# A change to a kernel

A Trainium2 kernel in raw Bass. Each change is traced through the code before it is run; then its result is given, and at the end why.

## The inputs

From the reference program:

~~~python
kernel_name = 'mk_recurrent_d1_jaxref_r4_1a1044'
_drawn_inputs = setup_inputs
def setup_inputs(seed: int=0):
    np.random.seed(seed)
    _w = jnp.asarray
    def _L0_attn_setup():
        import jax, jax.numpy as jnp
        import numpy as np
        BASE_THETA = 0.5
        K_DOP = 0.2
        K_NOR = 0.15
        K_SERO = 0.1
        DIM = 256
        key = jax.random.key(seed)
        ks = jax.random.split(key, 9)
        scale = 1.0 / np.sqrt(DIM)
        x = jax.random.normal(ks[0], (2, 512, DIM), dtype=jnp.float32)
        Wq = jax.random.normal(ks[1], (DIM, DIM), dtype=jnp.float32) * scale
        bq = jnp.zeros((DIM,), dtype=jnp.float32)
        Wk = jax.random.normal(ks[2], (DIM, DIM), dtype=jnp.float32) * scale
        bk = jnp.zeros((DIM,), dtype=jnp.float32)
        Wv = jax.random.normal(ks[3], (DIM, DIM), dtype=jnp.float32) * scale
        bv = jnp.zeros((DIM,), dtype=jnp.float32)
        Wo = jax.random.normal(ks[4], (DIM, DIM), dtype=jnp.float32) * scale
        bo = jnp.zeros((DIM,), dtype=jnp.float32)
        return {'x': x, 'Wq': Wq, 'bq': bq, 'Wk': Wk, 'bk': bk, 'Wv': Wv, 'bv': bv, 'Wo': Wo, 'bo': bo}
    _L0_attn_in = _L0_attn_setup()
    def _L0_ffn_setup():
        import jax, jax.numpy as jnp
        import numpy as np
        B, S, D, E, H = (4, 512, 256, 8, 1024)
        key = jax.random.key(seed)
        ks = jax.random.split(key, 7)
        scale_d = 1.0 / np.sqrt(D)
        scale_h = 1.0 / np.sqrt(H)
        return {'x': jax.random.normal(ks[0], (B, S, D), dtype=jnp.float32), 'Wr': jax.random.uniform(ks[1], (D, E), jnp.float32, -scale_d, scale_d), 'br': jnp.zeros((E,), jnp.float32), 'W1': jax.random.uniform(ks[2], (E, D, H), jnp.float32, -scale_d, scale_d), 'b1': jax.random.uniform(ks[3], (E, H), jnp.float32, -scale_d, scale_d), 'W2': jax.random.uniform(ks[4], (E, H, D), jnp.float32, -scale_h, scale_h), 'b2': jax.random.uniform(ks[5], (E, D), jnp.float32, -scale_h, scale_h)}
    _L0_ffn_in = _L0_ffn_setup()
    _d = {'L0_attn_x': _L0_attn_in['x'], 'L0_attn_Wq': _L0_attn_in['Wq'], 'L0_attn_bq': _L0_attn_in['bq'], 'L0_attn_Wk': _L0_attn_in['Wk'], 'L0_attn_bk': _L0_attn_in['bk'], 'L0_attn_Wv': _L0_attn_in['Wv'], 'L0_attn_bv': _L0_attn_in['bv'], 'L0_attn_Wo': _L0_attn_in['Wo'], 'L0_attn_bo': _L0_attn_in['bo'], 'L0_ffn_Wr': _L0_ffn_in['Wr'], 'L0_ffn_br': _L0_ffn_in['br'], 'L0_ffn_W1': _L0_ffn_in['W1'], 'L0_ffn_b1': _L0_ffn_in['b1'], 'L0_ffn_W2': _L0_ffn_in['W2'], 'L0_ffn_b2': _L0_ffn_in['b2']}
    _x0 = _d['L0_attn_x']
    _d['L0_attn_x'] = jax.random.normal(jax.random.fold_in(jax.random.key(seed), 1), (4, 1024, 256), dtype=_x0.dtype)
    del _x0
    return _d
def setup_inputs(seed=0):
    import zlib
    import numpy as np
    out = dict(_drawn_inputs(seed))
    spreads = {'L0_attn_bq': (0.0, 0.8),
     'L0_attn_bk': (0.0, 0.8),
     'L0_attn_bv': (0.0, 0.8),
     'L0_attn_bo': (0.0, 0.8),
     'L0_ffn_br': (0.0, 0.612)}
    factors = {'L0_attn_Wq': 4.104,
     'L0_attn_Wk': 3.927,
     'L0_attn_Wv': 3.808,
     'L0_attn_Wo': 3.193,
     'L0_ffn_Wr': 3.069,
     'L0_ffn_W1': 3.018,
     'L0_ffn_b1': 8.0,
     'L0_ffn_W2': 2.841,
     'L0_ffn_b2': 8.0}
    for name, (base, spread) in spreads.items():
        noise = np.random.default_rng([zlib.crc32(name.encode()), seed]).standard_normal(out[name].shape)
        drawn = base * np.exp(spread * noise) if base else spread * noise
        out[name] = jnp.asarray(drawn.astype(out[name].dtype))
    for name, factor in factors.items():
        out[name] = (out[name] * factor).astype(out[name].dtype)
    return out
~~~

## The kernel

This version passes the check below. Parts that the changes do not touch are left out, as marked.

~~~python
from contextlib import ExitStack
import concourse.bass as bass
from concourse import mybir
P = 128
F32 = mybir.dt.float32
F32R = mybir.dt.float32r
I32 = mybir.dt.int32
ALU = mybir.AluOpType
ACT = mybir.ActivationFunctionType
X = mybir.AxisListType.X
LN_EPS = 1e-5
BASE_THETA, K_SIGMOID, K_TANH, K_RELU = 0.5, 0.2, 0.15, 0.1
def block_attention_moe(nc, x, Wq, bq, Wk, bk, Wv, bv, Wo, bo, Wr, br, W1, b1, W2, b2, out):
    B, S, D = x.shape
    E, _, H = W1.shape
    DC = D // P
    HC = H // P
    TPB = S // P
    NT = B * TPB
    UNIT = 2 * P
    MAX_UNITS = NT // 2 + E - 1
    HALF = S // 2
# ... lines 23 to 26 left out
    PAD = 48
# ... lines 28 to 36 left out
    with ExitStack() as ctx:
        def sb(name, shape, dt=F32):
            return ctx.enter_context(nc.sbuf_tensor(name, shape, dt))
        def sem(name):
            return ctx.enter_context(nc.semaphore(name))
        def view(stack, name, shape, dt=F32):
            return stack.enter_context(nc.sbuf_tensor(name, shape, dt))
        ps = ctx.enter_context(nc.psum_tensor("ps", [P, 8, 512], F32))
        ident = sb("ident", [P, P])
        before = sb("before", [P, P])
        before_r, ones_r = sb("before_r", [P, P], F32R), sb("ones_r", [P, P], F32R)
        ones = sb("ones", [P, P])
        zeros = sb("zeros", [P, 1])
        warm = sb("warm", [P, 4])
# ... lines 51 to 57 stand in the diff
        attn_const = sb("attn_const", [P, D])
        M_hi, M_lo = sb("M_hi", [P, DC, D], F32R), sb("M_lo", [P, DC, D], F32R)
        G_hi, G_lo = sb("G_hi", [P, DC, D], F32R), sb("G_lo", [P, DC, D], F32R)
        R_parts = sb("R_parts", [P, DC, PAD], F32R)
        small_w = sb("small_w", [P, DC, PAD])
# ... lines 63 to 70 left out
        xnT_hi, xnT_lo = [sb("xnT_hi", [P, DC, S], F32R)], [sb("xnT_lo", [P, DC, S], F32R)]
# ... lines 72 to 87 left out
        with ExitStack() as second:
            for kept, name in ((xnT_hi, "xnT_hi_2"), (xnT_lo, "xnT_lo_2"), (u_hi, "u_hi_2"), (u_lo, "u_lo_2")):
                kept.append(view(second, name, [P, DC, S], F32R))
# ... lines 91 to 95 left out
        with ExitStack() as ends:
            g_tile, x_tile = view(ends, "g_tile", [P, RING, D]), view(ends, "x_tile", [P, RING, D])
        w1_raw_odd, w2_raw_odd = sb("w1_raw_odd", [P, DC, H]), sb("w2_raw_odd", [P, HC, D])
# ... lines 99 to 107 stand in the diff
            hidT_h, hidT_l = view(experts, "hidT_h", [P, HC, UNIT], F32R), view(experts, "hidT_l", [P, HC, UNIT], F32R)
        theta = sb("theta", [P, 2, S])
        tanh_s, relu_s = sb("tanh_s", [P, S]), sb("relu_s", [P, S])
        pT_hi = [sb(f"pT_hi{i}", [P, TPB, P], F32R) for i in range(2)]
        pT_lo = [sb(f"pT_lo{i}", [P, TPB, P], F32R) for i in range(2)]
        with ExitStack() as late:
            half_s = view(late, "half_s", [P, 2, D])
        with ExitStack() as moe_rows:
            y_sb, g_sb = view(moe_rows, "y_sb", [P, 2, D]), view(moe_rows, "g_sb", [P, 2, D])
            row = view(moe_rows, "row", [P, 2, D])
# ... lines 118 to 129 left out
        column_i, column, lane = sb("column_i", [P, NT], I32), sb("column", [P, NT]), sb("lane", [P, NT])
        x0_in = [sem("x0_in0"), sem("x0_in1")]
        x_in = [None] + [sem(f"x_in{b}") for b in range(1, B)]
        small_in, wqk_in, wo_in, wv_in, router_in = (sem("small_in"), sem("wqk_in"), sem("wo_in"), sem("wv_in"),
                                                     sem("router_in"))
# ... lines 135 to 145 stand in the diff
        var_ready, std_ready, scales_ready = sem("var_ready"), sem("std_ready"), sem("scales_ready")
        xn_act, xn_dve, xn_pool = sem("xn_act"), sem("xn_dve"), sem("xn_pool")
        lnT_done, lnT_hi, lnT_lo = sem("lnT_done"), sem("lnT_hi"), sem("lnT_lo")
# ... lines 149 to 166 left out
        u_done, u_high, u_ready = sem("u_done"), sem("u_high"), sem("u_ready")
# ... lines 168 to 178 left out
        chunked = lambda w: w.rearrange("(c p) n -> p c n", p=P)
        pair_of = lambda bank: bank.rearrange("p (i d) -> p i d", d=D)
        blocks_of = lambda bank: bank.rearrange("p (c n) -> p c n", n=P)
# ... lines 182 to 188 stand in the diff
        V_BANKS = [[0, 1, 2, 3], [4, 5, 4, 5], [7, 7, 7, 7], [7, 7, 7, 7]]
        def u_job(b, q):
            if b == 0:
                return q % 2, q // 2, U_BANKS[b][q]
            return q // 2, q % 2, U_BANKS[b][q]
# ... lines 194 to 231 left out
        def _(sp):
            def load_x(first, count, done):
                sp.dma_start(xn_all[:, first:first + count, :],
# ... lines 235 to 243 stand in the diff
                sp.dma_start(raw_of(e)[0][:, :, :], W1[e].rearrange("(c p) n -> p c n", p=P)
                             ).then_inc(w1_in[place_of(e)], 16)
            def load_w2(e):
# ... lines 247 to 251 left out
            def store_xn(b):
                sp.dma_start(xn_rows[b * S:(b + 1) * S, :].rearrange("(i p) d -> p i d", p=P),
                             xn_all[:, b * TPB:(b + 1) * TPB, :]).then_inc(xn_out, 16)
# ... lines 255 to 262 stand in the diff
                sp.wait_ge(xn_pool, i + 3)
                store_xn(b)
                if i < 2:
# ... lines 266 to 271 left out
            def load_b2(e):
                sp.dma_start(b2_all[e % 2][:, :], b2[e:e + 1, :].to_broadcast([P, D])).then_inc(b2_in, 16)
            def load_turned(b):
                sp.wait_ge(lnT_lo, 4 + DC * (b - 1))
# ... lines 276 to 328 left out
        def _(pool):
# ... lines 330 to 347 left out
            def normalize(tiles):
                for i in tiles:
                    last = nc.gpsimd.tensor_scalar(xn_all[:, i, :], xn_all[:, i, :], rstd[:, i:i + 1],
                                                   shift[:, i:i + 1], ALU.mult, ALU.add)
                last.then_inc(xn_pool, 1)
# ... lines 353 to 358 left out
            def low_w2(e):
                for i, piece in enumerate(halves(w2_hi[0])):
                    pool.wait_ge(w2_high, e * 2 + i + 1)
                    nc.gpsimd.tensor_tensor(w2_lo[e % 2][:, piece, :], raw_of(e)[1][:, piece, :],
                                            w2_hi[e % 2][:, piece, :].bitcast(F32), ALU.subtract
                                            ).then_inc(w2_split, 1)
            pool.wait_ge(scales_ready, 1)
            normalize(range(3, 4))
            pool.wait_ge(scales_ready, 2)
# ... lines 368 to 373 stand in the diff
            low_w1(0)
            low_w2(0)
            pool.wait_ge(masks_ready, 6)
# ... lines 377 to 379 left out
            for q in range(4):
                for i in range(q * TPB, (q + 1) * TPB):
                    last = nc.gpsimd.tensor_scalar(token_at[:, i, :], column_id[:, :], column[:, i:i + 1],
                                                   token_id[:, i:i + 1], ALU.is_equal, ALU.mult)
# ... lines 384 to 405 left out
            for p, n in enumerate(COMBINED):
# ... lines 407 to 418 left out
                nc.gpsimd.tensor_tensor(g_tile[:, spot, :], half, g_tile[:, spot, :], ALU.mult).then_inc(scaled, 1)
                pool.wait_ge(scaled, p + 1)
                pool.wait_ge(xt_in[spot], turn * 16)
                nc.gpsimd.tensor_tensor(g_tile[:, spot, :], g_tile[:, spot, :], x_tile[:, spot, :], ALU.add
# ... lines 423 to 428 stand in the diff
            act.dma_start(wo_raw[:, :, :], chunked(Wo)).then_inc(wo_in, 16)
# ... lines 430 to 436 stand in the diff
                act.wait_ge(var_ready, group + 1)
                nc.scalar.activation(std[:, tiles], std[:, tiles], ACT.Sqrt).then_inc(std_ready, 1)
            def normalize(tiles):
                for i in tiles:
# ... lines 441 to 448 stand in the diff
                    act.wait_ge(kept_out, 16)
                    act.wait_ge(logits_done, 3)
                kept = passing_xT if i < 2 else own_xT
                nc.scalar.activation(kept[:, q % 2, (q // 2) * HALF:(q // 2 + 1) * HALF], ps[:, TURN_BANKS[q], :],
                                     ACT.Copy).then_inc(turned_kept, 1)
            def high_u(b, q):
                act.wait_ge(u_done, b * 4 + q + 1)
                m, h, bank = u_job(b, q)
                nc.scalar.activation(u_hi[place_of_batch(b)][:, m, h * HALF:(h + 1) * HALF], ps[:, bank, :], ACT.Identity,
                                     bias=r_col[:, m:m + 1]).then_inc(u_high, 1)
# ... lines 459 to 462 left out
            def high_xT(b, chunks=range(DC)):
# ... lines 464 to 471 left out
                for k in chunks:
                    nc.scalar.activation(xnT_hi[place_of_batch(b)][:, k, :], own_xT[:, k, :], ACT.Copy
                                         ).then_inc(lnT_hi, 1)
            def high_w1(landed, par, raw, pieces):
                act.wait_ge(landed[0], landed[1] * 16)
                for cols in HIDDEN_HALVES[pieces]:
                    nc.scalar.activation(w1_hi[par][:, :, cols], raw[:, :, cols], ACT.Copy).then_inc(w1_high, 1)
            def high_w2(landed, par, raw, pieces):
                act.wait_ge(landed[0], landed[1] * 16)
                for piece in halves(raw)[pieces]:
                    nc.scalar.activation(w2_hi[par][:, piece, :], raw[:, piece, :], ACT.Copy).then_inc(w2_high, 1)
            both = slice(0, 2)
            def acts(n, h):
                j = n % TPB
                bank, cols = ps[:, S_BANK + 2 * (j % 2) + h, :], slice(h * HALF, (h + 1) * HALF)
                act.wait_ge(scores_done, n * 2 + h + 1)
                nc.scalar.activation(theta[:, j % 2, cols], bank, ACT.Tanh, bias=c_half[:, n:n + 1], scale=0.5)
                nc.scalar.activation(tanh_s[:, cols], bank, ACT.Tanh, bias=c_all[:, n:n + 1]).then_inc(tanhs_done, 1)
                nc.scalar.activation(relu_s[:, cols], bank, ACT.Relu, bias=c_all[:, n:n + 1], scale=KR
                                     ).then_inc(acts_done, 1)
            def exps(n):
                j = n % TPB
                act.wait_ge(theta_done, n + 1)
                for h in range(2):
                    part = theta[:, j % 2, h * HALF:(h + 1) * HALF]
                    nc.scalar.activation(part, part, ACT.Exp, bias=neg_max[:, j % 2, 1:2], scale=-1.0
                                         ).then_inc(exp_done, 1)
            def transposed_high(n):
                if n in ROUTING:
                    act.wait_ge(pT_done, n * 2 + 1)
                    nc.scalar.activation(pT_hi[n % 2][:, 0:TPB // 2, :], blocks_of(pT_bank(n, 0)), ACT.Copy
                                         ).then_inc(pT_hi0, 1)
                act.wait_ge(pT_done, n * 2 + 2)
                nc.scalar.activation(pT_hi[n % 2][:, TPB // 2:, :], blocks_of(pT_bank(n, 1)), ACT.Copy
# ... lines 506 to 512 stand in the diff
                                     ACT.Copy).then_inc(lnT_hi, 1)
            square_root(0, slice(0, 4))
            act.wait_ge(scales_ready, 1)
# ... lines 516 to 537 stand in the diff
            for q in range(2, 4):
                keep_turned(0, q)
            for h in range(2):
                acts(1, h)
            nc.scalar.activation(warm[:, 2:3], zeros[:, 0:1], ACT.Sqrt)
            square_root(3, slice(TPB, 3 * TPB))
# ... lines 544 to 575 left out
            def row_high(u):
                act.wait_ge(rowT_done, u + 1)
                nc.scalar.activation(rowT_h[:, :, :], ps[:, ROW_BANK, :].rearrange("p (c n) -> p c n", c=DC),
                                     ACT.Copy).then_inc(rowT_hi, 1)
# ... lines 580 to 589 left out
            def gelus_half(u, par):
                act.wait_ge(hid_done, u * 4 + 1)
                act.wait_ge(hidT_ready, u * 4 + 1)
                nc.scalar.activation(hid[:, 0, :], ps[:, HID_BANK, :], ACT.Copy).then_inc(act_kept, 1)
# ... lines 594 to 603 left out
                for s in range(2, 4):
                    nc.scalar.activation(hidT_h[:, 2 * s:2 * s + 2, 0:P], half_gelus(s), ACT.Copy).then_inc(gelu_done, 1)
            def gate(u):
                act.wait_ge(y_biased, u + 1)
                act.wait_ge(g_stored, u * 16 + 16)
                nc.scalar.activation(g_sb[:, :, :], y_sb[:, :, :], ACT.Tanh, scale=0.5).then_inc(y_tanh, 1)
# ... lines 610 to 613 left out
            def pick_b1(e):
                nc.scalar.activation(b1_now[:, e % 2, :], b1_cols[:, e * HC:(e + 1) * HC], ACT.Copy).then_inc(b1_picked, 1)
# ... lines 616 to 706 left out
        def _(pe):
            mm = nc.tensor.matmul
            def product(dst, a_hi, a_lo, b_hi, b_lo, first, last):
                mm(dst, a_hi, b_hi, start=first, stop=False)
                mm(dst, a_hi, b_lo, start=False, stop=False)
                return mm(dst, a_lo, b_hi, start=False, stop=last)
# ... lines 713 to 733 stand in the diff
                                               xn_all[:, i0 + i, k * P:(k + 1) * P], ident[:, :])
# ... lines 735 to 753 stand in the diff
                for k in range(DC):
                    if b == 0 and q % 2 == 0:
                        pe.wait_ge(lnT_lo, q + k + 1)
                    rows, cols = slice(m * P, (m + 1) * P), slice(h * HALF, (h + 1) * HALF)
                    last = product(ps[:, bank, :], M_hi[:, k, rows], M_lo[:, k, rows],
                                   xnT_hi[at][:, k, cols], xnT_lo[at][:, k, cols], k == 0, k == DC - 1)
                    if k == DC - 1:
# ... lines 761 to 770 stand in the diff
                    cols = slice((2 * q + i) * P, (2 * q + i + 1) * P)
                    for k in range(DC):
                        last = product(bank[:, i * D:(i + 1) * D], xnT_hi[at][:, k, cols], xnT_lo[at][:, k, cols],
# ... lines 774 to 778 left out
            def scores(n, turned_batch=None):
                j, at = n % TPB, place_of_batch(n // TPB)
                for h in range(2):
                    for k in range(DC):
                        rows, cols = slice(j * P, (j + 1) * P), slice(h * HALF, (h + 1) * HALF)
# ... lines 784 to 843 left out
            def route(i, t):
                kept = passing_xT if i < 2 else own_xT
# ... lines 846 to 852 left out
            def route_0(t):
                if t == 0:
                    pe.wait_ge(R_ready, 1)
                if t == 4:
                    pe.wait_ge(c_ready, 1)
                for k in range(DC):
                    cols = slice(t * P, (t + 1) * P)
                    bank = ps[:, 6, t * PAD:(t + 1) * PAD]
                    mm(bank, xnT_hi[0][:, k, cols], R_parts[:, k, :],
                       start=k == 0, stop=False)
                    last = mm(bank, xnT_lo[0][:, k, cols], R_parts[:, k, :],
# ... lines 864 to 878 stand in the diff
                                               wo_raw[:, fc, ec * P:(ec + 1) * P], ident[:, :])
            last.then_inc(woT_done, 1)
            u_product(0, 2, [0, 1])
            u_product(0, 3, [2, 3])
            pe.wait_ge(u_ready, 2)
# ... lines 884 to 890 stand in the diff
                    last = mm(ps[:, 7, m * D:(m + 1) * D], wv_raw[:, ec, m * P:(m + 1) * P], woT[:, ec, :],
                              start=ec == 0, stop=ec == DC - 1)
                    if m == DC - 1 and ec == DC - 1:
# ... lines 894 to 901 stand in the diff
            transposes(0)
            pe.wait_ge(G_ready, 1)
            for q in range(4):
# ... lines 905 to 937 left out
            pe.wait_ge(lnT_lo, 4 + DC)
# ... lines 939 to 952 left out
            def turn_rows(u):
                pe.wait_ge(row_in, u * 32 + 32)
                for k in range(DC):
                    for a in range(2):
                        first = (2 * k + a) * P
# ... lines 958 to 960 left out
            def hidden(u, par, split):
                pe.wait_ge(rowT_ready, u + 1)
                for c in range(HC):
# ... lines 964 to 966 left out
                    bank = ps[:, HID_BANK + c // 2, c % 2 * UNIT:(c % 2 + 1) * UNIT]
# ... lines 968 to 972 left out
            def tile_out(a, par, c):
                rows = slice(a * P, (a + 1) * P)
# ... lines 975 to 1032 left out
            def job(n):
                kind, b, q = next_job(n)
                if kind == "u":
                    if q:
                        pe.wait_ge(u_ready, b * 4 + q)
                    else:
                        pe.wait_ge(lnT_lo, 4 + DC * b)
# ... lines 1040 to 1095 left out
        def _(dve):
            v = nc.vector
            steps = [0]
            def step(ins):
                steps[0] += 1
                ins.then_inc(dve_step, 1)
                dve.wait_ge(dve_step, steps[0])
# ... lines 1103 to 1106 left out
            def row_statistics(tiles):
                for i in tiles:
                    last = v.bn_stats(stats[:, i, :], xn_all[:, i, :])
                return last
            def variances(first, stop):
                now = slice(first, stop)
                for i in range(first, stop):
                    last = v.bn_aggr(mean_var[:, i, :], stats[:, i, :])
                step(last)
                v.tensor_scalar(std[:, now], mean_var[:, now, 1], LN_EPS, None, ALU.add).then_inc(var_ready, 1)
            def scales(group, first, stop):
                now = slice(first, stop)
                dve.wait_ge(std_ready, group + 1)
                step(v.reciprocal(rstd[:, now], std[:, now]))
                v.scalar_tensor_tensor(shift[:, now], mean_var[:, now, 0], -1.0, rstd[:, now], ALU.mult, ALU.mult
                                       ).then_inc(scales_ready, 1)
            def low_xT_0(q):
                cols = slice((q // 2) * HALF, (q // 2 + 1) * HALF)
                dve.wait_ge(lnT_hi, q + 1)
                v.tensor_tensor(xnT_lo[0][:, q % 2, cols], ps[:, q, :], xnT_hi[0][:, q % 2, cols].bitcast(F32),
                                ALU.subtract).then_inc(lnT_lo, 1)
            def low_xT(b, chunks=range(DC)):
                at = place_of_batch(b)
                for k in chunks:
                    dve.wait_ge(lnT_hi, 4 + DC * (b - 1) + k + 1)
                    v.tensor_tensor(xnT_lo[at][:, k, :], own_xT[:, k, :], xnT_hi[at][:, k, :].bitcast(F32),
                                    ALU.subtract).then_inc(lnT_lo, 1)
            def low_u(b, q):
                dve.wait_ge(u_high, b * 4 + q + 1)
                m, h, bank = u_job(b, q)
                cols = slice(h * HALF, (h + 1) * HALF)
                v.scalar_tensor_tensor(u_lo[place_of_batch(b)][:, m, cols], ps[:, bank, :], r_col[:, m:m + 1],
                                       u_hi[place_of_batch(b)][:, m, cols].bitcast(F32), ALU.add, ALU.subtract).then_inc(u_ready, 1)
            def low_v(b, q):
                dve.wait_ge(v_high, b * 4 + q + 1)
                v.tensor_tensor(v_lo[place_of_batch(b)][:, 2 * q:2 * q + 2, 0:D], pair_of(ps[:, V_BANKS[b][q], :]),
                                v_hi[place_of_batch(b)][:, 2 * q:2 * q + 2, 0:D].bitcast(F32), ALU.subtract).then_inc(v_ready, 1)
            def score_offsets(cols, source):
                step(v.tensor_scalar(c_all[:, cols], source, kappa[:, 0:1], None, ALU.add))
                v.tensor_scalar(c_half[:, cols], c_all[:, cols], 0.5, None, ALU.mult).then_inc(c_ready, 1)
            def thetas(n, halves=range(2)):
                j = n % TPB
                for h in halves:
                    cols = slice(h * HALF, (h + 1) * HALF)
                    part = theta[:, j % 2, cols]
                    dve.wait_ge(tanhs_done, n * 2 + h + 1)
                    v.scalar_tensor_tensor(part, tanh_s[:, cols], KT, part, ALU.mult, ALU.add).then_inc(mixed, 1)
                    dve.wait_ge(mixed, n * 3 + 2 * h + 1)
                    dve.wait_ge(acts_done, n * 2 + h + 1)
                    least = neg_max[:, j % 2, h:h + 1]
                    ins = v.tensor_tensor_reduce(out=part, in0=part, in1=relu_s[:, cols], scale=-KA,
                                                 scalar=3.0e38 if h == 0 else neg_max[:, j % 2, 0:1],
                                                 op0=ALU.add, op1=ALU.min, accum_out=least)
                    ins.then_inc(mixed if h == 0 else theta_done, 1)
                    if h == 0 and len(halves) == 2:
                        dve.wait_ge(mixed, n * 3 + 2)
            def transposed_parts(n):
                dve.wait_ge(pT_done, n * 2 + 1)
                bank = [blocks_of(pT_bank(n, h)) for h in range(2)]
                hi, lo = pT_hi[n % 2], pT_lo[n % 2]
                if n not in ROUTING:
                    v.tensor_copy(hi[:, 0:4, :], bank[0]).then_inc(pT_hi0, 1)
                dve.wait_ge(pT_hi0, n + 1)
                v.tensor_tensor(lo[:, 0:4, :], bank[0], hi[:, 0:4, :].bitcast(F32), ALU.subtract).then_inc(pT_ready, 1)
                dve.wait_ge(pT_hi1, n + 1)
                v.tensor_tensor(lo[:, 4:8, :], bank[1], hi[:, 4:8, :].bitcast(F32), ALU.subtract).then_inc(pT_ready, 1)
            def finish(n):
                dve.wait_ge(pv_done, n + 1)
                bank = o_bank(n)
                v.reciprocal(rden[:, n % 2:n % 2 + 1], bank[:, D:D + 1]).then_inc(rden_ready, 1)
# ... lines 1177 to 1184 left out
                v.scalar_tensor_tensor(half, bank[:, 0:D], rden[:, n % 2:n % 2 + 1], attn_const[:, :],
                                       ALU.mult, ALU.add).then_inc(half_s_ready, 1)
# ... lines 1187 to 1194 left out
            v.memset(R_parts[:, :, 2 * SM:PAD].bitcast(F32), 0.0)
            step(v.memset(small_w[:, :, E + 1:PAD], 0.0))
            step(v.memset(keep_scan[:, :, 0:1], 0.0))
            def normalize(tiles):
                for i in tiles:
                    last = v.tensor_scalar(xn_all[:, i, :], xn_all[:, i, :], rstd[:, i:i + 1], shift[:, i:i + 1],
                                           ALU.mult, ALU.add)
# ... lines 1202 to 1214 stand in the diff
            scales(0, 0, 4)
# ... lines 1216 to 1241 stand in the diff
            for q in range(2, 4):
# ... lines 1243 to 1251 stand in the diff
            logits_0 = padded(ps[:, 6, 0:TPB * PAD])
            def score_offsets_0(tiles):
                step(v.tensor_scalar(c_all[:, tiles], logits_0[:, tiles, E], kappa[:, 0:1], None, ALU.add))
                step(v.tensor_tensor(c_all[:, tiles], logits_0[:, tiles, SM + E], c_all[:, tiles], ALU.add))
                v.tensor_scalar(c_half[:, tiles], c_all[:, tiles], 0.5, None, ALU.mult).then_inc(c_ready, 1)
            dve.wait_ge(logits_done, 1)
            score_offsets_0(slice(0, 4))
# ... lines 1259 to 1266 stand in the diff
                step(v.tensor_tensor(by_token(logits[:, :, tiles]), source[:, :, 0:E], over_rows(count), ALU.add))
            def assign(b):
                now, after = slice(b * TPB, (b + 1) * TPB), slice(b * TPB + 1, (b + 1) * TPB + 1)
                step(v.tensor_reduce(best[:, now], by_token(logits[:, :, now]), X, ALU.max))
                step(v.tensor_tensor(tagged[:, :, now], logits[:, :, now], over_experts(best[:, now], TPB), ALU.is_ge))
                step(v.scalar_tensor_tensor(tagged[:, :, now], tagged[:, :, now], float(-E), expert_key[:, :, now],
                                            ALU.mult, ALU.add))
                step(v.tensor_reduce(tag_all[:, now], by_token(tagged[:, :, now]), X, ALU.min))
                step(v.tensor_tensor(onehot[:, :, after], tagged[:, :, now], over_experts(tag_all[:, now], TPB),
                                     ALU.is_equal))
            def take_turned(i):
                b = TURNED[i]
                dve.wait_ge(logits_done, 3 + i)
                now = slice(b * TPB, (b + 1) * TPB)
# ... lines 1281 to 1290 stand in the diff
                                 logits_0[:, :, SM:SM + E], ALU.add))
            score_offsets_0(slice(4, TPB))
# ... lines 1293 to 1299 stand in the diff
            thetas(1)
            scales(3, TPB, 3 * TPB)
            transposed_parts(0)
# ... lines 1303 to 1348 left out
            v.tensor_scalar(column[:, :], column_i[:, :], 1.0, None, ALU.mult).then_inc(slot_g_ready, 1)
# ... lines 1350 to 1385 left out
            def row_low(u):
                dve.wait_ge(rowT_hi, u + 1)
                v.tensor_tensor(rowT_l[:, :, :], ps[:, ROW_BANK, :].rearrange("p (c n) -> p c n", c=DC),
                                rowT_h[:, :, :].bitcast(F32), ALU.subtract).then_inc(rowT_ready, 1)
# ... lines 1390 to 1423 left out
            def first_unit_of(u, full, e, par):
# ... lines 1425 to 1431 left out
                for i, cols in enumerate(HIDDEN_HALVES):
                    dve.wait_ge(w1_high, e * 2 + i + 3)
                    v.tensor_tensor(w1_lo[other][:, :, cols], raw[:, :, cols],
                                    w1_hi[other][:, :, cols].bitcast(F32), ALU.subtract).then_inc(w1_split, 1)
# ... lines 1436 to 1440 left out
            def low_w2(e, other, i):
# ... lines 1442 to 1444 left out
                v.tensor_tensor(w2_lo[other][:, piece, :], raw[:, piece, :],
                                w2_hi[other][:, piece, :].bitcast(F32), ALU.subtract).then_inc(w2_split, 1)
# ... lines 1447 to 1529 left out
            v.tensor_tensor(offset, g_last, attn_const[:, :], ALU.mult).then_inc(last_offset, 1)
            dve.wait_ge(last_offset, 1)
            dve.wait_ge(xt_in[n % RING], (n // RING + 1) * 16)
            v.tensor_tensor(x_last, x_last, offset, ALU.add).then_inc(last_added, 1)
# ... lines 1534 to 1540 left out
            v.tensor_tensor(g_last, g_last, x_last, ALU.add).then_inc(last_ready, 1)
# ... lines 1542 to 1559 left out
~~~

## The check

Each version is built for the chip and then run in the instruction-level simulator with its race detector on. The run must end, and the outputs must be finite and agree with the reference within bounds. A version can fail by a data race, a semaphore race, a deadlock, NaN or inf, wrong values, a read of memory that it has not written, or a refusal by the build. The simulator fills memory that was never written with NaN and refuses most reads of bytes that still belong to an earlier tile.

## Change 1, to the kernel above

~~~diff
--- before.py
+++ after.py
@@ -51,7 +51,7 @@
         bias_rows = sb("bias_rows", [3 * DC, P])
         bias_cols = sb("bias_cols", [P, 3 * DC])
         BQ, BK, BV = 0, DC, 2 * DC
-        bo_row = sb("bo_row", [1, D])
+        bo_all = sb("bo_all", [P, D])
         br_all = sb("br_all", [P, E])
         kappa = sb("kappa", [P, 1])
         r_col = sb("r_col", [P, DC])
@@ -99,9 +99,10 @@
         with ExitStack() as constants:
             view(constants, "batch_0_scores", [P, 4 * S])
             wq_raw, wv_raw = view(constants, "wq_raw", [P, DC, D]), view(constants, "wv_raw", [P, DC, D])
-            wk_raw = view(constants, "wk_raw", [P, DC, D])
+            wk_raw = view(constants, "wk_raw", [P, DC, D + 1])
             wo_raw, woT = view(constants, "wo_raw", [P, DC, D]), view(constants, "woT", [P, DC, D])
-            bq_wide, bv_wide = view(constants, "bq_wide", [P, DC, P]), view(constants, "bv_wide", [P, DC, P])
+            bv_wide = view(constants, "bv_wide", [P, DC, P])
+            bq_all, bk_all = view(constants, "bq_all", [P, D]), view(constants, "bk_all", [P, D])
         with ExitStack() as experts:
             w1_raw_even = view(experts, "w1_raw_even", [P, DC, H])
             w2_raw_even = view(experts, "w2_raw_even", [P, HC, D])
@@ -135,11 +136,11 @@
         masks_ready, pool_step, dve_step = sem("masks_ready"), sem("pool_step"), sem("dve_step")
         zeros_ready, b1_rows_in, tail_filled = sem("zeros_ready"), sem("b1_rows_in"), sem("tail_filled")
         passed = sem("passed")
-        biasT_done, bias_kept, M_done, r_done, offsets_done, woT_done = (
-            sem("biasT_done"), sem("bias_kept"), sem("M_done"), sem("r_done"), sem("offsets_done"), sem("woT_done"))
+        biasT_done, bias_kept, M_done, r_done, woT_done = (
+            sem("biasT_done"), sem("bias_kept"), sem("M_done"), sem("r_done"), sem("woT_done"))
+        pairs_in, bo_in, bo_halved = sem("pairs_in"), sem("bo_in"), sem("bo_halved")
         bv_ready = sem("bv_ready")
-        woT_kept, wide_ready, G_done, const_done = (sem("woT_kept"), sem("wide_ready"), sem("G_done"),
-                                                    sem("const_done"))
+        woT_kept, G_done, const_done = sem("woT_kept"), sem("G_done"), sem("const_done")
         M_high, M_ready, r_ready, R_ready, G_high, G_ready, const_kept = (
             sem("M_high"), sem("M_ready"), sem("r_ready"), sem("R_ready"), sem("G_high"), sem("G_ready"),
             sem("const_kept"))
@@ -182,7 +183,7 @@
         padded = lambda columns: columns.rearrange("p (c n) -> p c n", n=PAD)
         S_BANK, PT_BANK, O_BANK = 0, 4, 6
         TURN_BANKS = [7, 6, 7, 6]
-        BIAS_COL, R_COL, KAPPA_COL, KEY_COL = D, D + 3 * DC, 0, PAD
+        BIAS_COL, R_COL, M_BANK = D, D + 3 * DC, 2
         B1_COL = 2 * P
         HID_BANK, Y_BANK, ROW_BANK = 2, 6, 7
         U_BANKS = [[4, 5, 2, 3], [1, 2, 3, 0], [7, 7, 7, 7], [7, 7, 7, 7]]
@@ -235,9 +236,9 @@
                              x_rows[first * P:(first + count) * P, :].rearrange("(i p) d -> p i d", p=P)
                              ).then_inc(done, 16)
             load_x(0, 4, x0_in[0])
-            sp.dma_start(wk_raw[:, :, :], chunked(Wk)).then_inc(wqk_in, 16)
-            for first, src in ((BQ, bq), (BK, bk), (BV, bv)):
-                sp.dma_start(bias_rows[first:first + DC, :], src.rearrange("(c p) -> c p", p=P)).then_inc(small_in, 16)
+            sp.dma_start(wk_raw[:, :, 0:D], chunked(Wk)).then_inc(wqk_in, 16)
+            for kept, src in ((bq_all, bq), (bk_all, bk)):
+                sp.dma_start(kept[:, :], src.rearrange("(a d) -> a d", a=1).to_broadcast([P, D])).then_inc(pairs_in, 16)
             for b in TURNED:
                 load_x(b * TPB, TPB, x_in[b])
             def load_w1(e):
@@ -255,8 +256,8 @@
             def store_turned(i):
                 sp.wait_ge(turned_kept, 4 * (i + 1))
                 sp.dma_start(kept_xT[TURNED[i]], flat_xT(passing_xT)).then_inc(kept_out, 16)
-            sp.wait_ge(xn_act, 1)
-            sp.wait_ge(xn_dve, 2)
+            sp.wait_ge(xn_act, 2)
+            sp.wait_ge(xn_dve, 1)
             sp.wait_ge(xn_pool, 2)
             store_xn(0)
             for i, b in enumerate(TURNED):
@@ -368,6 +369,8 @@
             normalize(range(6, TPB))
             pool.wait_ge(scales_ready, 3)
             normalize(range(3 * TPB, 4 * TPB))
+            pool.wait_ge(bo_in, 16)
+            nc.gpsimd.tensor_scalar(bo_all[:, :], bo_all[:, :], 0.5, 0.0, ALU.mult, ALU.add).then_inc(bo_halved, 1)
             pool.wait_ge(scales_ready, 4)
             normalize(range(2 * TPB, 3 * TPB))
             normalize(range(TPB, 2 * TPB))
@@ -423,6 +426,8 @@
                                         ).then_inc(out_ready, 1)
         @block.scalar
         def _(act):
+            for first, src in ((BQ, bq), (BK, bk), (BV, bv)):
+                act.dma_start(bias_rows[first:first + DC, :], src.rearrange("(c p) -> c p", p=P)).then_inc(small_in, 16)
             act.dma_start(wq_raw[:, :, :], chunked(Wq)).then_inc(wqk_in, 16)
             act.dma_start(xn_all[:, 4:TPB, :], x_rows[4 * P:S, :].rearrange("(i p) d -> p i d", p=P)
                           ).then_inc(x0_in[1], 16)
@@ -430,7 +435,7 @@
             act.dma_start(wv_raw[:, :, :], chunked(Wv)).then_inc(wv_in, 16)
             act.dma_start(small_w[:, :, 0:E], chunked(Wr)).then_inc(router_in, 16)
             act.dma_start(br_all[:, :], br.rearrange("(a e) -> a e", a=1).to_broadcast([P, E])).then_inc(router_in, 16)
-            act.dma_start(bo_row[:, :], bo.rearrange("(a d) -> a d", a=1)).then_inc(router_in, 16)
+            act.dma_start(bo_all[:, :], bo.rearrange("(a d) -> a d", a=1).to_broadcast([P, D])).then_inc(bo_in, 16)
             act.wait_ge(zeros_ready, 1)
             nc.scalar.activation(warm[:, 0:1], zeros[:, 0:1], ACT.Sqrt)
             def square_root(group, tiles):
@@ -441,8 +446,6 @@
                     last = nc.scalar.activation(xn_all[:, i, :], xn_all[:, i, :], ACT.Identity,
                                                 scale=rstd[:, i:i + 1], bias=shift[:, i:i + 1])
                 last.then_inc(xn_act, 1)
-            def batch_tiles(b):
-                return slice(b * TPB, (b + 1) * TPB)
             def keep_turned(i, q):
                 act.wait_ge(turned, i * 4 + q + 1)
                 if i == 1 and q == 0:
@@ -506,7 +509,7 @@
                                      ).then_inc(pT_hi1, 1)
             def high_M(m):
                 act.wait_ge(M_done, m + 1)
-                nc.scalar.activation(M_hi[:, m, :], ps[:, 4 + m, 0:D], ACT.Copy).then_inc(M_high, 1)
+                nc.scalar.activation(M_hi[:, m, :], ps[:, M_BANK + m, 0:D], ACT.Copy).then_inc(M_high, 1)
             def high_xT_0(q):
                 act.wait_ge(lnT_done, q + 1)
                 nc.scalar.activation(xnT_hi[0][:, q % 2, (q // 2) * HALF:(q // 2 + 1) * HALF], ps[:, q, :],
@@ -516,22 +519,31 @@
             normalize(range(2))
             for m in range(DC):
                 high_M(m)
+            high_xT_0(0)
+            square_root(1, slice(4, TPB))
+            high_xT_0(1)
+            act.wait_ge(scales_ready, 2)
+            normalize(range(4, 6))
+            for q in range(2, 4):
+                high_xT_0(q)
+            act.wait_ge(r_ready, 1)
             for q in range(2):
-                high_xT_0(q)
-            square_root(1, slice(4, TPB))
-            act.wait_ge(r_ready, 1)
-            high_u(0, 0)
-            high_xT_0(2)
-            high_xT_0(3)
-            for q in range(1, 4):
                 high_u(0, q)
-            square_root(2, batch_tiles(3))
+            nc.scalar.activation(bv_wide[:, :, :], bias_cols[:, BV:BV + DC].rearrange("p (c n) -> p c n", n=1
+                                                                                      ).to_broadcast([P, DC, P]),
+                                 ACT.Copy).then_inc(bv_ready, 1)
+            act.wait_ge(woT_done, 1)
+            nc.scalar.activation(woT[:, :, :], ps[:, 7, :].rearrange("p (c f) -> p c f", c=DC), ACT.Copy
+                                 ).then_inc(woT_kept, 1)
+            for q in range(2, 4):
+                high_u(0, q)
+            square_root(2, slice(3 * TPB, 4 * TPB))
             nc.scalar.activation(warm[:, 1:2], zeros[:, 0:1], ACT.Exp)
             act.wait_ge(c_ready, 1)
-            acts(0, 0)
+            for h in range(2):
+                acts(0, h)
             act.wait_ge(G_done, 1)
             nc.scalar.activation(G_hi[:, :, :], pair_of(ps[:, 7, :]), ACT.Copy).then_inc(G_high, 1)
-            acts(0, 1)
             for q in range(2):
                 keep_turned(0, q)
             exps(0)
@@ -713,21 +725,22 @@
             pe.wait_ge(masks_ready, 1)
             for _ in range(8):
                 mm(ps[:, 3, 0:P], ident[:, :], ident[:, :], start=True, stop=True)
-            pe.wait_ge(wqk_in, 16 * 2)
-            for m in range(DC):
-                for ec in range(DC):
-                    last = mm(ps[:, 4 + m, 0:D], wq_raw[:, ec, m * P:(m + 1) * P], wk_raw[:, ec, :],
-                              start=ec == 0, stop=ec == DC - 1)
-                last.then_inc(M_done, 1)
             pe.wait_ge(small_in, 16 * 3)
             nr = 3 * DC
             nc.tensor.transpose(ps[:, 6, BIAS_COL:BIAS_COL + nr], bias_rows[:, :], ident[0:nr, 0:nr]
                                 ).then_inc(biasT_done, 1)
+            pe.wait_ge(bias_kept, 2)
+            pe.wait_ge(wqk_in, 16 * 2)
+            for m in range(DC):
+                for ec in range(DC):
+                    last = mm(ps[:, M_BANK + m, 0:D + 1], wq_raw[:, ec, m * P:(m + 1) * P], wk_raw[:, ec, :],
+                              start=ec == 0, stop=ec == DC - 1)
+                last.then_inc(M_done, 1)
             def turn_0(q):
                 k, i0 = q % 2, (q // 2) * 4
                 if q % 2 == 0:
-                    pe.wait_ge(xn_act, 1)
-                    pe.wait_ge(xn_dve, q // 2 + 1)
+                    pe.wait_ge(xn_act, q // 2 + 1)
+                    pe.wait_ge(xn_dve, 1)
                     pe.wait_ge(xn_pool, q // 2 + 1)
                 for i in range(4):
                     last = nc.tensor.transpose(ps[:, q, i * P:(i + 1) * P],
@@ -735,19 +748,34 @@
                 last.then_inc(lnT_done, 1)
             def repeated(column):
                 return bias_cols[:, column:column + 1].to_broadcast([P, PAD])
-            def bias_product(bank, column, weights, bias):
+            def r_product():
                 for m in range(DC):
                     for ec in range(DC):
-                        last = mm(ps[:, bank, column + m * PAD:column + (m + 1) * PAD],
-                                  weights[:, ec, m * P:(m + 1) * P], repeated(bias + ec),
+                        last = mm(ps[:, 6, R_COL + m * PAD:R_COL + (m + 1) * PAD],
+                                  wk_raw[:, ec, m * P:(m + 1) * P], repeated(BQ + ec),
                                   start=ec == 0, stop=ec == DC - 1)
-                return last
-            def offset_products():
-                pe.wait_ge(wide_ready, 1)
-                for ec in range(DC):
-                    mm(ps[:, 7, KAPPA_COL:KAPPA_COL + PAD], bq_wide[:, ec, :], repeated(BK + ec),
-                       start=ec == 0, stop=ec == DC - 1)
-                bias_product(7, KEY_COL, wq_raw, BK).then_inc(offsets_done, 1)
+                last.then_inc(r_done, 1)
+            def first_u():
+                def one(q, k, weights, rows, **ends):
+                    m, h, bank = u_job(0, q)
+                    return mm(ps[:, bank, :], weights[:, k, m * P:(m + 1) * P], rows[:, k, h * HALF:(h + 1) * HALF],
+                              **ends)
+                pe.wait_ge(M_high, DC)
+                for k in range(DC):
+                    pe.wait_ge(lnT_hi, k + 1)
+                    for q in range(2):
+                        one(q, k, M_hi, xnT_hi[0], start=k == 0, stop=False)
+                pe.wait_ge(M_ready, DC)
+                for k in range(DC):
+                    for q in range(2):
+                        one(q, k, M_lo, xnT_hi[0], start=False, stop=False)
+                turn_0(2)
+                turn_0(3)
+                for q in range(2):
+                    for k in range(DC):
+                        pe.wait_ge(lnT_lo, k + 1)
+                        last = one(q, k, M_hi, xnT_lo[0], start=False, stop=k == DC - 1)
+                    last.then_inc(u_done, 1)
             def u_product(b, q, routed=()):
                 m, h, bank = u_job(b, q)
                 at = place_of_batch(b)
@@ -761,10 +789,6 @@
                         last.then_inc(u_done, 1)
                     for t in routed[k:k + 1]:
                         route_0(t)
-                    if b == 0 and q == 0 and k == 0:
-                        offset_products()
-                    if b == 0 and q == 1:
-                        turn_0(2 + k)
             def v_product(b, q, routed_batch=None):
                 bank, at = ps[:, V_BANKS[b][q], :], place_of_batch(b)
                 for i in range(2):
@@ -864,15 +888,11 @@
                               start=False, stop=k == DC - 1)
                 if t % 4 == 3:
                     last.then_inc(logits_done, 1)
+            r_product()
             turn_0(0)
             turn_0(1)
-            pe.wait_ge(bias_kept, 1)
-            bias_product(6, R_COL, wk_raw, BQ).then_inc(r_done, 1)
-            pe.wait_ge(M_ready, DC)
-            u_product(0, 0)
-            u_product(0, 1)
+            first_u()
             pe.wait_ge(wo_in, 16)
-            pe.wait_ge(R_ready, 1)
             for ec in range(DC):
                 for fc in range(DC):
                     last = nc.tensor.transpose(ps[:, 7, ec * D + fc * P:ec * D + (fc + 1) * P],
@@ -884,7 +904,6 @@
             scores(0)
             pe.wait_ge(woT_kept, 1)
             pe.wait_ge(bv_ready, 1)
-            pe.wait_ge(router_in, 16 * 3)
             pe.wait_ge(wv_in, 16)
             for m in range(DC):
                 for ec in range(DC):
@@ -894,8 +913,8 @@
                         last.then_inc(G_done, 1)
                     route_0(4 + 2 * m + ec)
             for ec in range(DC):
-                mm(ps[:, PT_BANK, 0:D], bv_wide[:, ec, :], woT[:, ec, :], start=ec == 0, stop=False)
-            mm(ps[:, PT_BANK, 0:D], ones[0:1, :], bo_row[:, :], start=False, stop=True).then_inc(const_done, 1)
+                last = mm(ps[:, PT_BANK, 0:D], bv_wide[:, ec, :], woT[:, ec, :], start=ec == 0, stop=ec == DC - 1)
+            last.then_inc(const_done, 1)
             pe.wait_ge(u_ready, 4)
             scores(1, turned_batch=0)
             pe.wait_ge(const_kept, 1)
@@ -1202,13 +1221,11 @@
                 last.then_inc(xn_dve, 1)
             def low_M(m):
                 dve.wait_ge(M_high, m + 1)
-                v.tensor_tensor(M_lo[:, m, :], ps[:, 4 + m, 0:D], M_hi[:, m, :].bitcast(F32), ALU.subtract
+                v.tensor_tensor(M_lo[:, m, :], ps[:, M_BANK + m, 0:D], M_hi[:, m, :].bitcast(F32), ALU.subtract
                                 ).then_inc(M_ready, 1)
-            def widened(wide, bias, done):
-                for ec in range(DC):
-                    last = v.tensor_scalar(wide[:, ec, :], ones[:, :], bias_cols[:, bias + ec:bias + ec + 1], None,
-                                           ALU.mult)
-                last.then_inc(done, 1)
+            dve.wait_ge(biasT_done, 1)
+            v.tensor_copy(wk_raw[:, :, D], ps[:, 6, BIAS_COL + BK:BIAS_COL + BK + DC]).then_inc(bias_kept, 1)
+            v.tensor_copy(bias_cols[:, :], ps[:, 6, BIAS_COL:BIAS_COL + 3 * DC]).then_inc(bias_kept, 1)
             dve.wait_ge(x0_in[0], 16)
             step(row_statistics(range(4)))
             variances(0, 4)
@@ -1216,26 +1233,17 @@
             dve.wait_ge(scales_ready, 1)
             normalize(range(2, 3))
             dve.wait_ge(x0_in[1], 16)
-            statistics = row_statistics(range(4, TPB))
-            dve.wait_ge(biasT_done, 1)
-            v.tensor_copy(bias_cols[:, :], ps[:, 6, BIAS_COL:BIAS_COL + 3 * DC]).then_inc(bias_kept, 1)
+            step(row_statistics(range(4, TPB)))
+            variances(4, TPB)
             for m in range(DC):
                 low_M(m)
-            dve.wait_ge(bias_kept, 1)
-            widened(bq_wide, BQ, wide_ready)
+            scales(1, 4, TPB)
+            step(v.tensor_copy(small_w[:, :, E], ps[:, M_BANK:M_BANK + DC, D]))
             for q in range(2):
                 low_xT_0(q)
-            step(statistics)
-            variances(4, TPB)
-            scales(1, 4, TPB)
-            dve.wait_ge(scales_ready, 2)
-            normalize(range(4, 6))
             dve.wait_ge(r_done, 1)
             v.tensor_copy(r_col[:, :], padded(ps[:, 6, R_COL:R_COL + DC * PAD])[:, :, 0]).then_inc(r_ready, 1)
-            dve.wait_ge(router_in, 16 * 3)
-            dve.wait_ge(offsets_done, 1)
-            v.tensor_copy(kappa[:, :], ps[:, 7, KAPPA_COL:KAPPA_COL + 1])
-            step(v.tensor_copy(small_w[:, :, E], padded(ps[:, 7, KEY_COL:KEY_COL + DC * PAD])[:, :, 0]))
+            dve.wait_ge(router_in, 16 * 2)
             step(v.tensor_copy(R_parts[:, :, 0:SM], small_w[:, :, 0:SM]))
             v.tensor_tensor(R_parts[:, :, SM:2 * SM], small_w[:, :, 0:SM], R_parts[:, :, 0:SM].bitcast(F32),
                             ALU.subtract).then_inc(R_ready, 1)
@@ -1243,9 +1251,9 @@
                 low_xT_0(q)
             for q in range(2):
                 low_u(0, q)
-            widened(bv_wide, BV, bv_ready)
-            dve.wait_ge(woT_done, 1)
-            v.tensor_copy(woT[:, :, :], ps[:, 7, :].rearrange("p (c f) -> p c f", c=DC)).then_inc(woT_kept, 1)
+            dve.wait_ge(pairs_in, 16 * 2)
+            v.tensor_tensor_reduce(out=bq_all[:, :], in0=bq_all[:, :], in1=bk_all[:, :], scale=1.0, scalar=0.0,
+                                   op0=ALU.mult, op1=ALU.add, accum_out=kappa[:, :])
             dve.wait_ge(x_in[3], 16)
             step(row_statistics(range(3 * TPB, 4 * TPB)))
             variances(3 * TPB, 4 * TPB)
@@ -1259,8 +1267,6 @@
             scales(2, 3 * TPB, 4 * TPB)
             for q in range(2, 4):
                 low_u(0, q)
-            dve.wait_ge(x_in[2], 16)
-            row_statistics(range(2 * TPB, 3 * TPB))
             over_rows = lambda n: br_all[:, :].rearrange("p (a e) -> p a e", a=1).to_broadcast([P, n, E])
             def take_logits(tiles, source):
                 count = tiles.stop - tiles.start
@@ -1281,10 +1287,12 @@
                 source = padded(ps[:, 7, 0:TPB * PAD])
                 take_logits(now, source)
                 score_offsets(now, source[:, :, E])
+            thetas(0, [0])
+            dve.wait_ge(x_in[2], 16)
+            row_statistics(range(2 * TPB, 2 * TPB + 2))
             dve.wait_ge(G_high, 1)
             v.tensor_tensor(G_lo[:, :, :], pair_of(ps[:, 7, :]), G_hi[:, :, :].bitcast(F32), ALU.subtract
                             ).then_inc(G_ready, 1)
-            thetas(0, [0])
             dve.wait_ge(logits_done, 2)
             take_logits(slice(0, TPB), logits_0)
             step(v.tensor_tensor(by_token(logits[:, :, 0:TPB]), by_token(logits[:, :, 0:TPB]),
@@ -1293,7 +1301,10 @@
             dve.wait_ge(mixed, 2)
             thetas(0, [1])
             dve.wait_ge(const_done, 1)
-            v.tensor_scalar(attn_const[:, :], ps[:, PT_BANK, 0:D], 0.5, None, ALU.mult).then_inc(const_kept, 1)
+            dve.wait_ge(bo_halved, 1)
+            v.scalar_tensor_tensor(attn_const[:, :], ps[:, PT_BANK, 0:D], 0.5, bo_all[:, :], ALU.mult, ALU.add
+                                   ).then_inc(const_kept, 1)
+            row_statistics(range(2 * TPB + 2, 3 * TPB))
             dve.wait_ge(x_in[1], 16)
             step(row_statistics(range(TPB, 2 * TPB)))
             variances(TPB, 3 * TPB)
~~~

### Trace

**Step 1. The diff, hunk by hunk.**
- Buffers: `bo_row [1, D]` becomes `bo_all [P, D]`. `wk_raw` gains a column D. `bq_wide` goes, and `bq_all` and `bk_all` come.
- Semaphores: `offsets_done` and `wide_ready` go. `pairs_in`, `bo_in` and `bo_halved` come.
- `M_BANK = 2`: the M product moves from banks 4, 5 to banks 2, 3. `KAPPA_COL` and `KEY_COL` go.
- SP: the wk load fills `0:D`, and bq and bk are broadcast on `pairs_in`. The waits for `store_xn(0)` become act 2, dve 1.
- Pool: halves `bo_all` after `bo_in`.
- ACT: issues the bias row loads, normalizes tiles 4 and 5, builds `bv_wide` and copies `woT`. Its order changes.
- PE: the bias transpose comes first, then M with 257 columns, then `r_product`, `turn_0(0)`, `turn_0(1)` and `first_u`, which contains `turn_0(2)` and `turn_0(3)`.
- DVE: copies bk into `wk_raw[:, :, D]`, takes the router's key column from `ps[:, M_BANK:M_BANK + DC, D]`, reduces kappa, and adds `bo_all` into `attn_const`. Two `row_statistics` calls move.

**Step 2. Start-up: can the new order deadlock?** PE transposes the bias rows after `small_in` 48, from three ACT loads at 16 each. DVE waits `biasT_done` 1 and makes two copies, each raising `bias_kept`. PE waits `bias_kept` 2 and `wqk_in` 32 before M. ACT's `normalize(range(2))` needs `scales_ready` 1, which DVE's `scales(0, 0, 4)` gives with no need of M. The chain runs forward.

**Step 3. Who writes `wk_raw[:, :, D]`, and is the new product legal?** The DMA writes columns 0..255. DVE writes column 256 from two PSUM columns, BK and BK+1, and `bias_kept` 2 precedes the matmul. The output is 257 fp32 = 1028 bytes, inside a 2 KiB bank. Column 256 of row block m becomes sum over ec of wq.T bk, the old key column. It closes.

**Step 4. ACT, DVE and PE up to the first u.**
- `high_xT_0(0)` needs `lnT_done` 1 from `turn_0(0)`, which waits xn_act 1, xn_dve 1 and xn_pool 1. All come from the first scales.
- `square_root(1)` needs `var_ready` 2. DVE raises it right after the statistics of tiles 4..7.
- `scales(1, 4, TPB)` needs `std_ready` 2 from that root, and raises `scales_ready` to 2.
- ACT then normalizes 4 and 5 (xn_act 2), and Pool normalizes 6 and 7 (xn_pool 2).

No cycle appears.

**Step 5. Banks 2 and 3: who must finish before `turn_0(2)` writes?** `turn_0(q)` writes `ps[:, q, i * P:(i + 1) * P]` for i = 0..3, so q = 2 fills all 512 columns of bank 2, and q = 3 all of bank 3. The M product also sits there. Its readers are:
- ACT's `high_M(m)`, counted by `M_high`, awaited as `pe.wait_ge(M_high, DC)`.
- DVE's `low_M(m)`, counted by `M_ready`, awaited as `pe.wait_ge(M_ready, DC)`.
- DVE's `step(v.tensor_copy(small_w[:, :, E], ps[:, M_BANK:M_BANK + DC, D]))`, which reads column 256 of both banks.

The third raises only `dve_step`, which PE does not await in the printed lines. It sits after both `low_M` calls and after `scales(1, 4, TPB)`. Does another wait order it?

**Step 6. Every wait on PE before the `turn_0(2)` write.** In order inside `first_u`: `M_high` 2; `lnT_hi` 1 and 2; `M_ready` 2; then in `turn_0(2)` xn_act 2, xn_dve 1 and xn_pool 2.
- `M_ready` 2 is raised by the second `low_M`, before the copy in DVE's order.
- `lnT_hi` comes from ACT's `high_xT_0(0)` and `(1)`, which wait on `lnT_done` and not on the copy.
- xn_act 2 and xn_pool 2 follow `scales_ready` 2, raised by the `shift` instruction. The copy comes after that instruction in DVE's queue.
- xn_dve 1 follows `normalize(range(2, 3))`, far earlier.

The first semaphore that DVE raises for others after the copy is `lnT_lo`, in `low_xT_0(0)`. PE's `pe.wait_ge(lnT_lo, k + 1)` stands after `turn_0(2)` and `turn_0(3)`. So nothing orders the copy's read of banks 2 and 3 before PE's overwrite.

**Step 7. Is the gap real in the detector's sense?** After `scales_ready` 2, DVE goes to its tiny copy while ACT and Pool normalize two tiles each, so the copy would usually be earlier in time. That is timing, not an order. The Trainium skill's PSUM page says to guard PSUM by bank and quadrant with semaphores. Its error is for simultaneous access, and a late copy would read transposed activations as the router key. A detector that follows semaphores sees a DVE read and a PE write of the same elements with no edge.

**Step 8. Remaining places.**
- First u: `u_job(0, 0)` gives m 0, h 0, bank 4; `u_job(0, 1)` gives m 1, bank 5. Each bank holds one group: M_hi with hi, M_lo with hi, M_hi with lo. Complete.
- `r_product` writes bank 6 columns 262..357 after `bias_kept` 2, so the bias reads there are over. `route_0` at t = 0 waits `R_ready`, after the `r_col` copy.
- `bv_wide` reads `bias_cols` after `r_ready`, which DVE raises after that copy. It closes.
- `woT`: ACT copies bank 7 after `woT_done`, and PE awaits `woT_kept` before G.
- `router_in` has two loads left and the wait is 32, so `small_w` and `br_all` are covered.
- kappa: products of the broadcast bq and bk summed over 256 columns, scalar 0. Its reader follows several `step` waits on DVE.
- `attn_const` = 0.5 * product + halved bo, after `bo_halved` 1 and `const_done`. Equal to the old value.
- Later u jobs for q = 2, 3 write banks 2, 3 after `lnT_lo` waits, which follow the copy.
- Space: `constants` grows by 1032 bytes, and `experts` shares the region. The total cannot be formed from the printed lines.

**Step 9. Weighing.** No deadlock or wrong formula was found. The one fault is the key-column copy from banks 2 and 3, unordered with `turn_0(2)` and `turn_0(3)`: the only DVE signals PE has taken by then all precede it. The forecast is a data race on PSUM, reported even where the copy happens to be early enough for right values.

Verdict before the run: it fails with a data race (chance of passing: 8 in 100).

### Result

The version failed with a data race.

~~~text
PsumBankConflict: PSUM bank conflict (core 0): PE WRITE(ps) and the earlier DVE READ(ps) both use PSUM bank 2, partitions 0-31, and nothing orders them: the earlier instruction is DVE instruction #37 and engine PE is only synchronized with DVE instructions through #36.
Prior Instruction I-7686 : DVE TensorCopy out=[dt.float32@small_w_set+8:[[96, 128], [48, 2]]] in=[dt.float32@ps_set+1280:[[4096, 128], [512, 2]]]  update:S[dve_step]++1
Current Instruction I-3433 :  PE Matmult wait:S[xn_pool]>=2 out=[dt.float32@ps_set+1024:[[4096, 128], [1, 128]]] in=[dt.float32@ident_set:[[128, 128], [1, 128]], dt.float32@xn_all_set+1024:[[8192, 128], [1, 128]]] start_tensor_calc=True stop_tensor_calc=True is_transpose=True tile_size=(128, 128) tile_position=(0, 0) 
~~~

## Trying a fix

Steps 5 and 6 found this. DVE instruction #37 is the copy from `ps[:, M_BANK:M_BANK + DC, D]`; PE's `xn_pool` 2 vouches only through #36, the `shift` write. Moving the copy ahead of `scales(1, 4, TPB)` puts it behind that signal, covering banks 2 and 3.

~~~diff
--- before.py
+++ after.py
@@ -1238,6 +1238,6 @@
             for m in range(DC):
                 low_M(m)
+            step(v.tensor_copy(small_w[:, :, E], ps[:, M_BANK:M_BANK + DC, D]))
             scales(1, 4, TPB)
-            step(v.tensor_copy(small_w[:, :, E], ps[:, M_BANK:M_BANK + DC, D]))
             for q in range(2):
                 low_xT_0(q)
~~~

`step` completes the copy before the `shift` instruction raises `scales_ready` to 2. ACT and Pool take that count before raising `xn_act` and `xn_pool` to 2, and PE awaits both before `turn_0(2)`. The copy's input is ready after `low_M(1)`, so no cycle or extra count arises. The remaining risk is a second fault hidden by the early stop, in the moved statistics, the bias constants or the left-out bank waits; passing is more likely. Chance of passing: 77 in 100.

The patched version passed the check.

The run confirms that a completed copy ahead of `scales(1, 4, TPB)` is ordered before PE's writes, with no further report for either bank; it was not run on a chip. The patch cures the fault by a real order and keeps the whole change. The reciprocal and `shift` now stand behind the copy's completion. The printed lines show no other place to mend.

## Why change 1 failed

The deciding rule, from the message and the PSUM skill page, is that accesses to one bank and quadrant by two engines need an order. Before the change the key column came from bank 7, and its stepped copy preceded `R_ready`, which PE awaited before reusing that bank. On a chip an overlap raises `PSUM_COLLISION`, and a late copy would take transposed activations as the key; how often is not run.

The trace in hindsight. The forecast of a data race was right, and steps 5 and 6 decided it. Step 7 speaks of the same elements, but the check goes by bank: the reported transpose writes columns 0 to 127 of bank 2 and the copy reads column 256, which only the transpose for i = 2 in `turn_0(2)` overwrites. The message names bank 2; the same gap for bank 3 is likely by the code, since the copy reads both banks and `turn_0(3)` follows without a later DVE signal. Step 1 is inexact, with no effect on the forecast: it says that two `row_statistics` calls move, where the diff moves one call and splits it in two. Step 8's space check rested on left-out lines and was left open; the patched version keeps those buffers, so the build accepts them. The pass also supports steps 2 and 4 on deadlock and step 8 on the kappa, `woT` and `attn_const` values.

To carry over. When a product moves to PSUM banks that are soon overwritten, list every reader of the old contents on another engine and check that some wait ahead of the overwriting instruction can pass only after each read has completed, including a small extra read placed after the read that raises the awaited semaphore.
